# A change to a kernel

A Trainium2 kernel in Tile for eight cores. Each change is traced through the code before it is run; then its result is given, and at the end why.

## The inputs

From the reference program:

~~~python
kernel_name = 'mk_adj_ffn_d2_adj_r2_d70013'
~~~

The reference program's inputs, by name, type and shape, before any split over the cores:

~~~text
x: bfloat16 [128, 64, 128]
adj: bfloat16 [64, 64]
L0_gnn_W1: bfloat16 [128, 128]
L0_gnn_b1: bfloat16 [128]
L0_gnn_W2: bfloat16 [128, 128]
L0_gnn_b2: bfloat16 [128]
L0_ffn_Wg: bfloat16 [128, 8]
L0_ffn_bg: bfloat16 [8]
L0_ffn_W1: bfloat16 [8, 128, 512]
L0_ffn_b1: bfloat16 [8, 512]
L0_ffn_W2: bfloat16 [8, 512, 128]
L0_ffn_b2: bfloat16 [8, 128]
L1_gnn_Wg0: bfloat16 [128, 128]
L1_gnn_bg0: bfloat16 [128]
L1_gnn_Wg1: bfloat16 [128, 128]
L1_gnn_bg1: bfloat16 [128]
L1_gnn_Wih: bfloat16 [4, 512, 128]
L1_gnn_Whh: bfloat16 [4, 512, 128]
L1_gnn_bih: bfloat16 [4, 512]
L1_gnn_bhh: bfloat16 [4, 512]
L1_ffn_W1: bfloat16 [128, 512]
L1_ffn_b1: bfloat16 [512]
L1_ffn_Wg: bfloat16 [512, 8]
L1_ffn_bg: bfloat16 [8]
L1_ffn_Wd: bfloat16 [8, 512, 128]
L1_ffn_bd: bfloat16 [8, 128]
~~~

## The kernel

This version passes the check below. Parts that the changes do not touch are left out, as marked.

~~~python
import concourse.bass as bass
from concourse import mybir
F32 = mybir.dt.float32
BF = mybir.dt.bfloat16
F16 = mybir.dt.float16
I32 = mybir.dt.int32
A = mybir.AluOpType
AF = mybir.ActivationFunctionType
X = mybir.AxisListType.X
SC = 15.0
KP = 0.4
N = 64
F1 = 32
class Eig:
    def __init__(self, tc, adj, sb, ps, ps2, bg=None):
        self.tc, self.nc, self.adj, self.sb, self.ps, self.ps2 = tc, tc.nc, adj, sb, ps, ps2
        self.bg = bg
        self.cs = ps2
    def work(self, n=1):
        r = None
        for _ in range(n):
            if self.bg is not None:
                r = next(self.bg, None)
                if r is None:
                    self.bg = None
        return r
    def t(self, shape, dt=F32, name=None):
        pool = self.sb if name[:3] in ("st_", "ct_") or name == "e_TMP" else self.cs
        return pool.tile(shape, dt, name=name)
    def p(self, shape, tag, pool=None, dt=F32):
        tg, bufs = {"cps": ("A", 2), "ccp": ("B", 1), "sps": ("S", 1), "cnt1": ("N", 1), "warm": ("W", 1), "cnt": ("C", 2), "tr": ("C", 2)}[tag]
        t = self.ps.tile([128, 512], F32, name=tag, tag=tg, bufs=bufs)
        return t[0 : shape[0], 0 : shape[1]]
    def consts(self):
        nc = self.nc
        self.zb = self.t([128, 320], BF, name="c_zb")
        nc.vector.memset(self.zb[:], 0.0)
        self.mh = self.t([128, 1], name="c_mh")
        nc.vector.memset(self.mh[:], -0.5)
        ones = self.t([128, 128], name="c_ones")
        nc.vector.memset(ones[:], 1.0)
        idf = self.t([128, 128], name="c_idf")
        nc.gpsimd.affine_select(out=idf[:], in_=ones[:], pattern=[[-1, 128]], compare_op=A.is_equal, fill=0.0, base=0, channel_multiplier=1)
        idb = self.t([128, 128], BF, name="c_idb")
        nc.vector.tensor_copy(idb[:], idf[:])
        self.ones, self.idf, self.idb = ones, idf, idb
        rowi = self.t([128, 64], name="c_rowi")
        nc.gpsimd.iota(rowi[:], pattern=[[1, 64]], base=0, channel_multiplier=0, allow_small_or_imprecise_dtypes=True)
        pid = self.t([128, 1], name="c_pid")
        nc.gpsimd.iota(pid[:], pattern=[[0, 1]], base=0, channel_multiplier=1, allow_small_or_imprecise_dtypes=True)
        self.rowi, self.pidx = rowi, pid
        half = self.t([128, 64], name="c_half")
        nc.gpsimd.memset(half[:], 0.5)
        self.half = half
        self.mh64 = self.t([128, 64], name="c_mh64")
        nc.gpsimd.memset(self.mh64[:], -0.5)
        kp = self.t([128, 64], name="c_kp")
        kpi = self.t([128, 64], name="c_kpi")
        nc.vector.memset(kp[:], -1.0 / KP)
        nc.vector.memset(kp[:, 0:1], 1.0)
        nc.vector.memset(kpi[:], -KP)
        nc.vector.memset(kpi[:, 0:1], 1.0)
        z = self.t([128, 64], name="c_z")
        nc.vector.memset(z[:], 0.0)
        self.zero = z
        kps = self.t([128, 64], name="c_kps")
        kpis = self.t([128, 64], name="c_kpis")
        nc.vector.tensor_tensor_scan(kps[:], kp[:], z[:], 1.0, A.mult, A.add)
        nc.vector.tensor_tensor_scan(kpis[:], kpi[:], z[:], 1.0, A.mult, A.add)
        self.kps, self.kpis = kps, kpis
        sh = self.t([128, 128], BF, name="c_sh")
        nc.gpsimd.memset(sh[:], 0.0)
        nc.gpsimd.affine_select(out=sh[:], in_=sh[:], pattern=[[-1, 128]], compare_op=A.not_equal, fill=1.0, base=0, channel_multiplier=1)
        nc.gpsimd.affine_select(out=sh[:], in_=sh[:], pattern=[[-1, 128]], compare_op=A.not_equal, fill=-1.0, base=1, channel_multiplier=1)
        self.sh = sh
        fold = self.t([128, 64], BF, name="c_fold")
        nc.vector.tensor_tensor(out=fold[:], in0=idf[:, 0:64], in1=idf[:, 64:128], op=A.add)
        self.fold = fold
        rep = self.t([128, 128], BF, name="c_rep")
        nc.vector.memset(rep[:], 0.0)
        nc.vector.tensor_copy(rep[0:64, 0:64], idf[0:64, 0:64])
        nc.vector.tensor_copy(rep[0:64, 64:128], idf[0:64, 0:64])
        self.rep = rep
        jc = self.t([128, 1], name="c_jc")
        nc.vector.tensor_copy(jc[:], pid[:])
        nc.vector.tensor_scalar(jc[64:128, :], pid[64:128, :], -64.0, None, A.add)
        self.jc = jc
    def setup(self):
        nc = self.nc
        ab = self.ab
        af = self.t([64, 64], name="s_af")
        nc.vector.tensor_copy(af[:], ab[:])
        sps = self.p([128, 64], "cps")
        nc.tensor.matmul(sps[0:64, :], lhsT=ab[:], rhs=self.idb[0:64, 0:64], start=True, stop=False)
        nc.tensor.matmul(sps[0:64, :], lhsT=self.idb[0:64, 0:64], rhs=ab[:], start=False, stop=True)
        S = self.t([64, 64], name="s_S")
        rs = self.t([64, 1], name="s_rs")
        nc.vector.tensor_copy(S[:], sps[0:64, :])
        nc.vector.tensor_reduce(out=rs[:], in_=S[:], axis=X, op=A.add)
        dg = self.t([64, 1], name="s_dg")
        junk = self.t([64, 64], name="s_junk")
        nc.vector.tensor_tensor_reduce(out=junk[:], in0=af[:], in1=self.idf[0:64, 0:64], scale=1.0, scalar=0.0, op0=A.mult, op1=A.add, accum_out=dg[:])
        deg = self.t([64, 1], name="s_deg")
        nc.vector.tensor_tensor(out=deg[:], in0=rs[:], in1=dg[:], op=A.subtract)
        mask = self.t([64, 1], name="s_mask")
        nc.vector.tensor_scalar(mask[:], deg[:], 0.0, None, A.is_gt)
        degc = self.t([64, 1], name="s_degc")
        nc.vector.tensor_scalar(degc[:], deg[:], 1e-30, None, A.max)
        d = self.t([64, 1], name="s_d")
        nc.gpsimd.tensor_tensor(out=d[:], in0=degc[:], in1=self.mh[0:64, :], op=A.pow)
        nc.vector.tensor_tensor(out=d[:], in0=d[:], in1=mask[:], op=A.mult)
        self.filler(14)
        M1 = self.t([64, 64], name="s_M1")
        nc.vector.tensor_scalar(M1[:], S[:], d[:], SC / 2, A.mult, A.mult)
        mps = self.p([128, 64], "cps")
        nc.tensor.matmul(mps[0:64, :], lhsT=M1[:], rhs=self.idf[0:64, 0:64], start=True, stop=True)
        im = self.t([64, 1], name="s_im")
        nc.vector.tensor_scalar(im[:], mask[:], -SC, SC, A.mult, A.add)
        M = self.t([64, 64], name="s_M")
        nc.vector.tensor_scalar(M[:], mps[0:64, :], d[:], None, A.mult)
        nc.vector.scalar_tensor_tensor(out=M[:], in0=self.idf[0:64, 0:64], scalar=im[:], in1=M[:], op0=A.mult, op1=A.add)
        self.M = M
        self.filler(5)
        self.bound = (S, d, im)
    def grid(self):
        nc = self.nc
        S, d, im = self.bound
        ra = self.t([64, 1], name="s_ra")
        nc.vector.tensor_reduce(out=ra[:], in_=S[:], axis=X, op=A.add, apply_absolute_value=True)
        bn = self.t([64, 1], name="s_bn")
        nc.vector.scalar_tensor_tensor(out=bn[:], in0=ra[:], scalar=d[:], in1=d[:], op0=A.mult, op1=A.mult)
        nc.vector.tensor_scalar(bn[:], bn[:], 0.5 * SC * 1.0001, im[:], A.mult, A.add)
        self.bn = bn
    def grid_b(self):
        nc = self.nc
        bn = self.bn
        bps = self.p([128, 64], "cnt1")
        nc.tensor.matmul(bps[:], lhsT=bn[:].to_broadcast([64, 128]), rhs=self.idf[0:64, 0:64], start=True, stop=True)
        self.bps = bps
    def grid_c(self):
        nc = self.nc
        bps = self.bps
        bnd = self.t([128, 1], name="s_bnd")
        nc.vector.tensor_reduce(out=bnd[:], in_=bps[:], axis=X, op=A.max)
        nc.vector.tensor_scalar(bnd[:], bnd[:], KP, None, A.mult)
        self.bnd = bnd
        G = 128 * F1
        lam = self.t([128, F1], name="s_lam")
        nc.gpsimd.iota(lam[:], pattern=[[1, F1]], base=0, channel_multiplier=F1, allow_small_or_imprecise_dtypes=True)
        nc.vector.tensor_scalar(lam[:], lam[:], 2.0 / G, 1.0 / G - 1.0, A.mult, A.add)
        nc.vector.tensor_scalar(lam[:], lam[:], bnd[:], None, A.mult)
        self.lam1 = lam
        pb = self.t([128, F1], name="s_pb")
        nc.gpsimd.iota(pb[:], pattern=[[1, F1]], base=0, channel_multiplier=0, allow_small_or_imprecise_dtypes=True)
        nc.vector.tensor_scalar(pb[:], pb[:], 2.0 / (G * F1), 1.0 / (G * F1), A.mult, A.add)
        self.probe = pb
    def lanczos(self):
        nc = self.nc
        w = F1
        RC = self.t([64, 64], name="l_RC")
        AL = self.t([128, 64], name="l_AL")
        S = self.t([128, 64], name="l_S")
        IS = self.t([128, 64], name="l_IS")
        nal = self.t([128, 64], name="t_nal")
        b = self.t([128, 64], name="t_b")
        B = self.t([64, 64], name="l_B")
        nc.vector.tensor_copy(B[:], self.M[:])
        nc.vector.tensor_copy(RC[:, 0:1], self.idf[0:64, 0:1])
        R = [self.t([128, 64], name="l_R%d" % i) for i in range(2)]
        nc.vector.memset(R[0][:], 0.0)
        nc.vector.memset(R[0][:, 0:1], 1.0)
        nc.vector.memset(S[:, 0:1], KP * KP)
        nc.vector.memset(IS[:, 0:1], 1.0)
        junk = self.t([128, 64], name="l_junk")
        nac = [self.t([64, 1], name="l_nac%d" % i) for i in range(2)]
        rs = [self.t([64, 1], name="l_rs%d" % i) for i in range(2)]
        nc.gpsimd.memset(rs[1][:], 0.0)
        P = self.t([128, (N + 1) * w], name="st_Pa")
        Sg = self.t([128, (N + 1) * w], BF, name="ct_sa")
        Sp = self.t([128, N * w], BF, name="ct_pa")
        LA = [self.t([128, w], name="l_LA%d" % i) for i in range(2)]
        UU = [self.t([128, w], name="l_UU%d" % i) for i in range(2)]
        T2 = [self.t([128, w], name="l_T2%d" % i) for i in range(2)]
        v = lambda i: P[:, i * w : (i + 1) * w]
        nc.gpsimd.memset(v(0), 1.0)
        self.RC, self.AL, self.S, self.IS, self.nal, self.b = RC, AL, S, IS, nal, b
        CH = 8
        lu = None
        def grid_step(k):
            nc.scalar.activation(out=nal[:, k : k + 1], in_=AL[:, k : k + 1], func=AF.Copy, scale=-KP)
            la = LA[k % 2]
            nc.scalar.activation(out=la[:] if k else v(1), in_=self.lam1[:], func=AF.Identity, bias=nal[:, k : k + 1])
            if k > 0:
                nc.scalar.activation(out=b[:, k - 1 : k], in_=S[:, k : k + 1], func=AF.Copy, scale=IS[:, k - 1 : k])
                nc.scalar.activation(out=UU[k % 2][:], in_=v(k - 1), func=AF.Copy, scale=b[:, k - 1 : k])
                nc.gpsimd.tensor_tensor(out=T2[k % 2][:], in0=la[:], in1=v(k), op=A.mult)
                nc.gpsimd.tensor_tensor(out=v(k + 1), in0=T2[k % 2][:], in1=UU[k % 2][:], op=A.subtract)
            if k % CH == CH - 1:
                c = k - CH + 1
                a = c + 1 if c else 0
                nc.scalar.activation(out=Sg[:, a * w : (c + CH + 1) * w], in_=P[:, a * w : (c + CH + 1) * w], func=AF.Sign)
                nc.gpsimd.tensor_tensor(out=Sp[:, c * w : (c + CH) * w], in0=Sg[:, c * w : (c + CH) * w], in1=Sg[:, (c + 1) * w : (c + CH + 1) * w], op=A.mult)
        cnt = None
        def grid_count(c):
            for i in range(c, c + CH):
                nc.tensor.matmul(cnt[:], lhsT=self.idb[:], rhs=Sp[:, i * w : (i + 1) * w], start=(i == 0), stop=(i == N - 1))
        def lu_op():
            if lu is not None:
                next(lu, None)
        for k in range(N):
            if k == 34:
                lu = self.ludet()
            Rk, Rn = R[k % 2], R[(k + 1) % 2]
            if k > 0:
                sps = self.p([128, 1], "sps")
                nc.tensor.matmul(sps[:], lhsT=RC[:, k : k + 1].to_broadcast([64, 128]), rhs=RC[:, k : k + 1], start=True, stop=True)
                lu_op()
                nc.vector.reciprocal(IS[:, k : k + 1], sps[:])
                nc.scalar.activation(out=S[:, k : k + 1], in_=sps[:], func=AF.Copy, scale=KP * KP)
            cps = self.p([128, 64], "cps")
            nc.tensor.matmul(cps[:], lhsT=RC[:, k : k + 1].to_broadcast([64, 128]), rhs=B[:], start=True, stop=True)
            if k < N - 1:
                ccp = self.p([64, 1], "ccp")
                nc.tensor.matmul(ccp[:], lhsT=B[:], rhs=RC[:, k : k + 1], start=True, stop=True)
            lu_op()
            nc.vector.tensor_tensor_reduce(out=junk[:], in0=Rk[:], in1=cps[:], scale=IS[:, k : k + 1], scalar=0.0, op0=A.mult, op1=A.add, accum_out=AL[:, k : k + 1])
            if k < N - 1:
                nc.vector.scalar_tensor_tensor(out=nac[k % 2][:], in0=ccp[:], scalar=IS[0:64, k : k + 1], in1=rs[(k + 1) % 2][:], op0=A.mult, op1=A.subtract)
                nc.vector.scalar_tensor_tensor(out=RC[:, k + 1 : k + 2], in0=RC[:, k : k + 1], scalar=AL[0:64, k : k + 1], in1=ccp[:], op0=A.mult, op1=A.subtract)
                nc.vector.scalar_tensor_tensor(out=B[:], in0=Rk[0:64, :], scalar=nac[k % 2][:], in1=B[:], op0=A.mult, op1=A.subtract, reverse1=True)
                nc.vector.scalar_tensor_tensor(out=Rn[:], in0=Rk[:], scalar=AL[:, k : k + 1], in1=cps[:], op0=A.mult, op1=A.subtract)
                nc.scalar.activation(out=rs[k % 2][:], in_=RC[:, k : k + 1], func=AF.Copy, scale=IS[0:64, k : k + 1])
            if k == 0:
                self.grid()
            if k == 1:
                self.grid_b()
                self.grid_c()
            if k == 3:
                cnt = self.p([128, w], "cnt1")
                grid_step(0)
                grid_step(1)
            if k > 2:
                grid_step(k - 1)
            if k % CH == 3 and k > CH:
                grid_count(k - 3 - CH)
            busy = self.work() if k >= 4 else 0
            if k < N - 1:
                self.filler(4 if busy != 2 else 2)
        grid_step(N - 1)
        grid_count(N - CH)
        self.cnt1 = self.t([128, w], BF, name="e_cnt")
        nc.vector.tensor_scalar(self.cnt1[:], cnt[:], -0.5, 32.0, A.mult, A.add)
        self.lu = lu
    def filler(self, n):
        ps = self.p([128, 320], "warm")
        for _ in range(n):
            self.nc.tensor.matmul(ps[:], lhsT=self.zb[:, 0:128], rhs=self.zb[:], start=True, stop=True)
    def tables(self):
        nc = self.nc
        sqS = self.t([128, 64], name="t_sqS")
        nc.gpsimd.tensor_tensor(out=sqS[:], in0=self.IS[:], in1=self.mh64[:], op=A.pow)
        self.sqS = sqS
        tp = self.t([128, 64], name="t_tp")
        nc.gpsimd.tensor_tensor(out=tp[:], in0=self.kps[:], in1=self.IS[:], op=A.mult)
        self.tp = tp
    def sturm(self, lam, nal, b, w, name):
        nc = self.nc
        P = self.t([128, (N + 1) * w], name="st_P" + name)
        v = lambda i: P[:, i * w : (i + 1) * w]
        nc.vector.memset(v(0), 1.0)
        nc.vector.tensor_scalar(v(1), lam[:], nal[:, 0:1], None, A.add)
        tmp = [self.t([128, w], name="st_t%d_%s" % (i, name)) for i in range(2)]
        for i in range(1, N):
            for _ in range(2):
                next(self.lu, None)
            t = tmp[i % 2]
            nc.vector.scalar_tensor_tensor(out=t[:], in0=lam[:], scalar=nal[:, i : i + 1], in1=v(i), op0=A.add, op1=A.mult)
            nc.vector.scalar_tensor_tensor(out=v(i + 1), in0=v(i - 1), scalar=b[:, i - 1 : i], in1=t[:], op0=A.mult, op1=A.subtract, reverse1=True)
        return P
    def count(self, P, w, lhsT, name):
        nc = self.nc
        cps = self.p([128, w], "cnt")
        Sg = self.t([128, (N + 1) * w], BF, name="ct_s" + name)
        Sp = self.t([128, N * w], BF, name="ct_p" + name)
        CH = 16
        for c in range(0, N, CH):
            a = c + 1 if c else 0
            nc.scalar.activation(out=Sg[:, a * w : (c + CH + 1) * w], in_=P[:, a * w : (c + CH + 1) * w], func=AF.Sign)
            nc.vector.tensor_tensor(out=Sp[:, c * w : (c + CH) * w], in0=Sg[:, c * w : (c + CH) * w], in1=Sg[:, (c + 1) * w : (c + CH + 1) * w], op=A.mult)
            for i in range(c, c + CH):
                nc.tensor.matmul(cps[:], lhsT=lhsT, rhs=Sp[:, i * w : (i + 1) * w], start=(i == 0), stop=(i == N - 1))
        return cps
    def eigenvalues(self):
        nc = self.nc
        w = F1
        G = 128.0 * w
        cnt = self.cnt1
        E = self.t([128, 128], BF, name="e_E")
        c0 = self.t([128, 1], name="e_c0")
        nc.vector.tensor_copy(c0[:], cnt[:, 0:1])
        nc.vector.tensor_scalar(E[:, 0:64], self.rowi[:], c0[:], None, A.is_lt)
        nc.vector.tensor_scalar(E[:, 64:128], self.rowi[:], c0[:], None, A.is_lt)
        dps = self.p([128, w], "cnt")
        nc.tensor.matmul(dps[:], lhsT=self.sh[:], rhs=cnt[:], start=True, stop=True)
        D = self.t([128, w + 1], BF, name="e_D")
        nc.vector.memset(D[:, w : w + 1], 1.0)
        nc.vector.tensor_copy(D[:, 0:w], dps[:])
        rps = self.p([128, w + 1], "cnt")
        nc.tensor.matmul(rps[:], lhsT=E[:], rhs=D[:], start=True, stop=True)
        cm = self.t([128, w], name="e_cm")
# ... lines 311 to 316 left out
        F = 32
        lam = self.t([128, F], name="e_lam2")
        nc.vector.tensor_scalar(lam[:], self.probe[:], pos[:], self.bnd[:], A.add, A.mult)
        nal2 = self.t([128, 64], name="e_nal2")
        b2 = self.t([128, 64], name="e_b2")
# ... lines 322 to 324 left out
        nc.vector.tensor_copy(b2[64:128, 0:63], self.b[64:128, 62::-1])
        P2 = self.sturm(lam, nal2, b2, F, "b")
        c2 = self.count(P2, F, self.rep[:], "b")
        th = self.t([128, 1], name="e_th")
# ... lines 329 to 346 left out
        W = self.t([128, F], name="e_W")
# ... lines 348 to 351 left out
        lj = self.t([128, 1], name="e_lj")
        nc.vector.tensor_tensor_reduce(out=junk[:], in0=W[:], in1=lam[:], scale=1.0, scalar=0.0, op0=A.mult, op1=A.add, accum_out=lj[:])
        self.lj = lj
        PS = self.t([128, 64], name="e_PS")
        TMP = self.t([128, 64 * F], name="e_TMP")
# ... lines 357 to 359 left out
    def vectors(self):
        nc = self.nc
        PS = self.PS
# ... lines 363 to 386 left out
        C = self.t([64, 64], name="v_C")
# ... lines 388 to 390 left out
        V = self.t([64, 64], name="v_V")
# ... lines 392 to 399 left out
    def ludet(self):
# ... lines 401 to 403 left out
        W = self.t([32, 32], name="u_W")
        nc.gpsimd.tensor_tensor(out=W[:], in0=self.RC[0:32, 0:32], in1=rq[:], op=A.mult)
        for _ in range(14):
            yield 1
        rw = [self.t([32, 32], name="u_rw%d" % i) for i in range(2)]
        sc = [self.t([32, 4], name="u_sc%d" % i) for i in range(2)]
        DD = self.t([32, 2], name="u_DD")
        self.DD = DD
        for i in range(1, 32):
            r, s = rw[i % 2], sc[i % 2]
            nc.vector.stream_shuffle(r[:, i:32], W[:, i:32], [i] * 32)
            yield 1
            nc.vector.tensor_scalar(s[:, 0:1], r[:, i : i + 1], 0.0, 2.0, A.is_ge, A.mult)
            yield 1
            if i == 15:
                nc.vector.tensor_scalar(DD[:, 0:1], s[:, 0:1], -1.0, 1.0, A.mult, A.add)
# ... lines 420 to 422 left out
            nc.vector.scalar_tensor_tensor(out=s[:, 1:2], in0=s[:, 0:1], scalar=-1.0, in1=r[:, i : i + 1], op0=A.add, op1=A.add)
            yield 1
            nc.vector.reciprocal(s[:, 2:3], s[:, 1:2])
            yield 1
            nc.vector.scalar_tensor_tensor(out=s[:, 3:4], in0=W[:, i : i + 1], scalar=-1.0, in1=s[:, 2:3], op0=A.mult, op1=A.mult)
            yield 1
            nc.vector.scalar_tensor_tensor(out=W[:, i + 1 : 32], in0=r[:, i + 1 : 32], scalar=s[:, 3:4], in1=W[:, i + 1 : 32], op0=A.mult, op1=A.add)
            yield 1
    def signs(self):
        nc = self.nc
        V = self.V
        dps = self.p([64, 2], "cnt")
        nc.tensor.matmul(dps[:], lhsT=self.ones[0:32, 0:64], rhs=self.DD[:], start=True, stop=True)
        u = self.t([64, 4], name="g_u")
# ... lines 437 to 450 left out
    def transpose(self, src, name):
        nc = self.nc
        ps = self.p([64, 64], "tr")
        nc.tensor.matmul(ps[:], lhsT=src, rhs=self.idf[0:64, 0:64], start=True, stop=True)
        o = self.t([64, 64], name=name)
        nc.vector.tensor_copy(o[:], ps[:])
        return o
    def refine(self):
        nc = self.nc
        RT = self.transpose(self.RC[:], "r_RT")
        CT = self.transpose(self.C[:], "r_CT")
        ups = self.p([64, 64], "tr")
        nc.tensor.matmul(ups[:], lhsT=RT[:], rhs=CT[:], start=True, stop=True)
        U = self.t([64, 64], name="r_U")
# ... lines 465 to 467 left out
        UT = self.t([64, 64], name="r_UT")
# ... lines 469 to 471 left out
        MU = self.t([64, 64], name="r_MU")
        nc.vector.tensor_scalar(MU[:], mps[:], KP, None, A.mult)
        lps = self.p([64, 64], "tr")
        nc.tensor.matmul(lps[:], lhsT=self.lj[0:64, :].to_broadcast([64, 64]), rhs=self.idf[0:64, 0:64], start=True, stop=True)
# ... lines 476 to 490 left out
        E = self.t([64, 64], name="r_E")
# ... lines 492 to 501 left out
    def solve1(self):
        self.filler(8)
        self.setup()
        self.lanczos()
        self.work(1000)
    def solve2(self):
        self.tables()
        self.eigenvalues()
        for _ in self.lu:
            pass
        self.vectors()
        self.signs()
        return self.refine()
T = 8
def input_shard_spec():
    return {"x": (("core_a", "core_b", "hbm"), None, None)}
class Net:
    def __init__(self, tc, ins, out, sb, ps):
        self.tc, self.nc, self.ins, self.out, self.sb, self.ps = tc, tc.nc, ins, out, sb, ps
    def t(self, shape, dt=F32, name=None, bufs=None):
        tg = {"xh2": "xh", "xh3": "xh", "xh4": "xh", "xT": "zT", "zT2": "zT", "zT3": "zT", "xT2": "hT", "s_h1": "hT", "s_y1": "y", "z16b": "z16"}.get(name, name)
        pool = self.sb2 if name in ("H", "ev", "g_o", "xo", "z16", "z16b", "hT", "s_hv") else self.sb
        return pool.tile(shape, dt, name=name, tag=tg, bufs=bufs or 1)
    def pt(self, tag):
        return self.ps.tile([128, 512], F32, name="ps" + tag, tag=tag, bufs=2)
    def load(self):
        nc, ins = self.nc, self.ins
        self.eig = Eig(self.tc, ins["adj"], self.ep, self.ps, self.sb, None)
        self.eig.ab = self.t([64, 64], BF, name="s_ab")
        nc.sync.dma_start(out=self.eig.ab[:], in_=ins["adj"])
        X_ = self.t([128, T, 128], name="X")
        xb = self.t([128, T, 128], BF, name="xb")
# ... lines 534 to 576 left out
    def pre(self):
        nc = self.nc
        idb = self.eig.idb
        wwf = self.t([128, 2, 128], name="wwf")
        nc.gpsimd.tensor_copy(wwf[:], self.ww[:])
        yield 1
        c = self.pt("D")
        nc.tensor.matmul(c[:, 0:69], lhsT=self.cols[0:69, :], rhs=idb[0:69, 0:69], start=True, stop=True)
        col = self.t([128, 69], name="col")
        nc.scalar.copy(out=col[:], in_=c[:, 0:69])
        self.col = col
        self.lb = self.t([128, 16], name="lb")
        nc.gpsimd.tensor_tensor(out=self.lb[:], in0=col[:, 37:53], in1=col[:, 53:69], op=A.add)
        yield 1
        xh = self.t([128, T, 128], name="xh")
        for h in range(2):
            yield from self.ln(self.xb, xh, h, nc.gpsimd)
        xT = self.t([128, T * 128], name="xT")
        y = self.t([128, T, 128], name="y")
        for h in range(2):
            yield from self.tr32(xh, h, [(nc.scalar, xT)])
            p = self.pt("D")
            for t in range(4):
                tt = h * 4 + t
                nc.tensor.matmul(p[:, t * 128 : t * 128 + 128], lhsT=xT[:, tt * 128 : tt * 128 + 128], rhs=wwf[:, 0, :], start=True, stop=True)
                yield 2
            nc.scalar.copy(out=y[:, h * 4 : h * 4 + 4, :], in_=p[:].rearrange("p (t f) -> p t f", f=128))
            yield 1
        self.y, self.wwf, self.xh, self.xT = y, wwf, xh, xT
        self.gwf = self.t([128, 8], name="gwf")
        nc.gpsimd.tensor_copy(self.gwf[:], self.gw[:])
        self.wgf = self.t([128, 2, 128], name="wgf")
        nc.gpsimd.tensor_copy(self.wgf[:], self.wg[:])
        self.b2f = self.t([8, 2, 128], name="b2f")
        nc.gpsimd.tensor_copy(self.b2f[:], self.b2[:])
        ob = self.t([1, 128], BF, name="ob")
        nc.gpsimd.memset(ob[:], 1.0)
        self.ob = ob
        ab = self.eig.ab
        bd = self.t([128, 128], name="bda")
        nc.gpsimd.memset(bd[:], 0.0)
        p = self.pt("D")
        nc.tensor.matmul(p[0:64, 0:64], lhsT=ab[:], rhs=idb[0:64, 0:64], start=True, stop=True)
        nc.scalar.copy(out=bd[0:64, 0:64], in_=p[0:64, 0:64])
        nc.scalar.copy(out=bd[64:128, 64:128], in_=p[0:64, 0:64])
        self.bda = bd
        yield 1
        self.wT = []
        for nm, src in (("wihT", self.wih), ("whhT", self.whh)):
            o = self.t([128, 16, 128], BF, name=nm)
            for g in range(4):
                p = self.pt("D")
                for k in range(4):
                    nc.tensor.matmul(p[:, k * 128 : k * 128 + 128], lhsT=src[:, g * 4 + k, :], rhs=idb[:], start=True, stop=True)
                nc.scalar.copy(out=o[:, g * 4 : g * 4 + 4, :], in_=p[:].rearrange("p (t f) -> p t f", f=128))
                yield 1
            self.wT.append(o)
    def ln(self, x, xh, h, eng=None):
        nc = self.nc
        st = self.t([128, 4, 6], name="ln_st", bufs=2)
        mv = self.t([128, 4, 2], name="ln_mv", bufs=2)
        for t in range(4):
            nc.vector.bn_stats(out=st[:, t, :], in_=x[:, h * 4 + t, :])
            nc.vector.bn_aggr(out=mv[:, t, :], in_=st[:, t, :])
            yield 1
        rs = self.t([128, 4], name="ln_rs", bufs=2)
        nc.gpsimd.tensor_scalar(rs[:], mv[:, :, 1], 1e-5, None, A.add)
        nc.gpsimd.tensor_tensor(out=rs[:], in0=rs[:], in1=self.mhalf[:], op=A.pow)
        for t in range(4):
            (eng or nc.vector).tensor_scalar(xh[:, h * 4 + t, :], x[:, h * 4 + t, :], mv[:, t, 0:1], rs[:, t : t + 1], A.subtract, A.mult)
            yield 1
    def tr32(self, xh, h, outs):
        nc = self.nc
        p = self.pt("D")
        for t in range(4):
            nc.tensor.matmul(p[:, t * 128 : t * 128 + 128], lhsT=xh[:, h * 4 + t, :], rhs=self.eig.idf[:], start=True, stop=True)
            yield 2
        for eng, o in outs:
            if eng is nc.scalar:
                eng.copy(out=o[:, h * 512 : h * 512 + 512], in_=p[:])
            else:
                eng.tensor_copy(o[:, h * 512 : h * 512 + 512], p[:])
        yield 1
    def run(self, g):
        for _ in g:
            pass
    def gnn0(self, up, upT):
        nc = self.nc
        bu = self.t([128, 128], name="bu")
        but = self.t([128, 128], name="but")
        nc.gpsimd.memset(bu[:], 0.0)
        nc.gpsimd.memset(but[:], 0.0)
        nc.vector.tensor_copy(bu[0:64, 0:64], up)
        nc.scalar.copy(out=bu[64:128, 64:128], in_=up)
        nc.vector.tensor_copy(but[0:64, 0:64], upT)
        nc.scalar.copy(out=but[64:128, 64:128], in_=upT)
        hT = self.t([128, T * 128], name="xT2")
        o = self.t([128, T, 128], name="g_o")
        for h in range(2):
            p = self.pt("A")
            for t in range(4):
                nc.tensor.matmul(p[:, t * 128 : t * 128 + 128], lhsT=self.y[:, h * 4 + t, :], rhs=bu[:], start=True, stop=True)
            nc.scalar.activation(out=hT[:, h * 512 : h * 512 + 512], in_=p[:], func=AF.Relu, bias=self.col[:, 0:1])
        for h in range(2):
            p = self.pt("B")
            for t in range(4):
                tt = h * 4 + t
                nc.tensor.matmul(p[:, t * 128 : t * 128 + 128], lhsT=hT[:, tt * 128 : tt * 128 + 128], rhs=self.wwf[:, 1, :], start=True, stop=False)
                nc.tensor.matmul(p[:, t * 128 : t * 128 + 128], lhsT=self.ob[:], rhs=self.rows[:, 0, :], start=False, stop=True)
            nc.vector.tensor_copy(o[:, h * 4 : h * 4 + 4, :], p[:].rearrange("p (t f) -> p t f", f=128))
        for h in range(2):
# ... lines 688 to 692 left out
    def bias_acc(self, w, i):
        nc = self.nc
        wT = self.t([8, T * 128], name="wTt", bufs=1)
        for h in range(2):
            p = self.pt("D")
            for t in range(4):
                nc.tensor.matmul(p[0:8, t * 128 : t * 128 + 128], lhsT=w[:, h * 4 + t, :], rhs=self.eig.idf[:], start=True, stop=True)
            nc.scalar.copy(out=wT[:, h * 512 : h * 512 + 512], in_=p[0:8, :])
        for h in range(2):
# ... lines 702 to 707 left out
    def bc(self, ap):
        return ap.unsqueeze(2).to_broadcast([128, T, 8])
    def ffn0(self):
# ... lines 711 to 739 left out
        for e in range(8):
            H = self.t([128, 4, T * 128], F16, name="H", bufs=2)
# ... lines 742 to 757 left out
    def gnn1(self):
# ... lines 759 to 768 left out
        for l in range(2):
            for h in range(2):
# ... lines 771 to 777 left out
                for t in range(4):
                    nc.tensor.matmul(p[:, t * 128 : t * 128 + 128], lhsT=y[:, h * 4 + t, :], rhs=self.bda[:], start=True, stop=True)
                nc.scalar.activation(out=(hv if l else h1)[:, h * 512 : h * 512 + 512], in_=p[:], func=AF.Relu)
            src = h1
        self.hv = hv
    def lstm(self):
# ... lines 784 to 786 left out
        for p in range(1, 5):
            nw = 64 // p
            nb = 8 if p == 1 else 16
            for b0 in range(0, 16, nb):
                n = nb * nw
                c = None
                hh = None
                for t in range(p):
                    gs = []
                    for g in range(4):
                        if t == 0 and g == 1:
                            gs.append(None)
                            continue
                        ps = self.pt("ABCD"[g])
# ... lines 801 to 803 left out
                        if t > 0:
                            nc.tensor.matmul(ps[:, 0:n], lhsT=whh[:, (p - 1) * 4 + g, :], rhs=hh[:, 0:n], start=False, stop=True)
                        gt = self.t([128, 512], F16 if g != 2 else F32, name="lg%d" % g, bufs=2)
                        k = (p - 1) * 4 + g
                        nc.scalar.activation(out=gt[:, 0:n], in_=ps[:, 0:n], func=AF.Tanh if g == 2 else AF.Sigmoid, bias=self.lb[:, k : k + 1])
                        gs.append(gt)
                    cn = self.t([128, 512], name="lc", bufs=2)
                    nc.vector.tensor_tensor(out=cn[:, 0:n], in0=gs[0][:, 0:n], in1=gs[2][:, 0:n], op=A.mult)
                    if t > 0:
                        cf = self.t([128, 512], name="lcf", bufs=2)
                        nc.vector.tensor_tensor(out=cf[:, 0:n], in0=gs[1][:, 0:n], in1=c[:, 0:n], op=A.mult)
                        nc.vector.tensor_tensor(out=cn[:, 0:n], in0=cn[:, 0:n], in1=cf[:, 0:n], op=A.add)
                    c = cn
                    th = self.t([128, 512], F16, name="lth", bufs=2)
                    nc.scalar.activation(out=th[:, 0:n], in_=c[:, 0:n], func=AF.Tanh)
                    if t < p - 1:
                        hh = self.t([128, 512], F16, name="lhh", bufs=2)
                        nc.vector.tensor_tensor(out=hh[:, 0:n], in0=gs[3][:, 0:n], in1=th[:, 0:n], op=A.mult)
                    else:
                        o = hv[:, b0 : b0 + nb, p - 1 : (nw - 1) * p + p : p]
                        r = lambda a: a[:, 0:n].rearrange("q (b w) -> q b w", w=nw)
                        nc.vector.tensor_tensor(out=o, in0=r(gs[3]), in1=r(th), op=A.mult)
        for h in range(2):
            p = self.pt("A")
            for t in range(4):
                tt = h * 4 + t
                nc.tensor.matmul(p[:, t * 128 : t * 128 + 128], lhsT=self.hv[:, tt * 128 : tt * 128 + 128], rhs=self.eig.idb[:], start=True, stop=True)
            xs = self.X[:, h * 4 : h * 4 + 4, :]
            nc.vector.tensor_tensor(out=xs, in0=xs, in1=p[:].rearrange("p (t f) -> p t f", f=128), op=A.add)
    def ffn1(self):
# ... lines 834 to 838 left out
            self.run(self.tr32(xh, h, [(nc.vector, z16)]))
        H = self.t([128, 4, T * 128], F16, name="H", bufs=2)
        for c in range(4):
            for h in range(2):
                p = self.pt("A")
                nc.tensor.matmul(p[:], lhsT=self.fw1[:, c * 128 : c * 128 + 128], rhs=z16[:, h * 512 : h * 512 + 512], start=True, stop=True)
                nc.scalar.activation(out=H[:, c, h * 512 : h * 512 + 512], in_=p[:], func=AF.Gelu, bias=self.col[:, 33 + c : 34 + c])
        lp = self.pt("D")
        for t in range(T):
            for c in range(4):
                nc.tensor.matmul(lp[:, t * 8 : t * 8 + 8], lhsT=H[:, c, t * 128 : t * 128 + 128], rhs=self.fwg[:, c, :], start=(c == 0), stop=False)
            nc.tensor.matmul(lp[:, t * 8 : t * 8 + 8], lhsT=self.ob[:], rhs=self.r8[:, 1, :], start=False, stop=True)
        lg = self.t([128, T, 8], name="lgb")
        mx = self.t([128, T], name="mxb")
        lv = lp[:, 0:64].rearrange("p (t e) -> p t e", e=8)
        nc.vector.tensor_reduce(out=mx[:], in_=lv, axis=X, op=A.max)
        nc.vector.tensor_tensor(out=lg[:], in0=lv, in1=self.bc(mx[:]), op=A.subtract)
        th = self.t([128, T, 8], name="thb")
        nc.scalar.activation(out=th[:], in_=lg[:], func=AF.Tanh, scale=0.5)
        dn = self.t([128, T, 8], name="dnb")
        nc.vector.tensor_scalar(dn[:], th[:], -1.0, 1.0, A.mult, A.add)
        nc.vector.reciprocal(dn[:], dn[:])
        nc.vector.scalar_tensor_tensor(out=dn[:], in0=th[:], scalar=1.0, in1=dn[:], op0=A.add, op1=A.mult)
        sm = self.t([128, T], name="smb")
        nc.vector.tensor_reduce(out=sm[:], in_=dn[:], axis=X, op=A.add)
        nc.vector.reciprocal(sm[:], sm[:])
        w = self.t([128, T, 8], name="w_e2")
        nc.vector.tensor_scalar(w[:], lg[:], 0.0, None, A.is_ge)
        nc.vector.tensor_tensor(out=w[:], in0=w[:], in1=self.bc(sm[:]), op=A.mult)
        self.bias_acc(w, 1)
        for e in range(8):
            for h in range(2):
                p = self.pt("B")
                for t in range(4):
                    tt = h * 4 + t
                    for c in range(4):
                        nc.tensor.matmul(p[:, t * 128 : t * 128 + 128], lhsT=H[:, c, tt * 128 : tt * 128 + 128], rhs=self.wd[:, e, c, :], start=(c == 0), stop=(c == 3))
                for t in range(4):
                    tt = h * 4 + t
                    nc.vector.scalar_tensor_tensor(out=self.X[:, tt, :] if e < 7 else self.xo[:, tt, :], in0=p[:, t * 128 : t * 128 + 128], scalar=w[:, tt, e : e + 1], in1=self.X[:, tt, :], op0=A.mult, op1=A.add)
    def go(self):
        nc = self.nc
        self.ep = self.tc.tile_pool(name="ep", bufs=1)
        self.load()
        self.mhalf = self.t([128, 4], name="mhalf")
        nc.gpsimd.memset(self.mhalf[:], -0.5)
        self.eig.consts()
        self.eig.bg = self.pre()
        PS = lambda n: self.tc.tile_pool(name=n, bufs=2, space=bass.MemoryType.PSUM)
        with self.ep as self.eig.sb:
            with PS("ps1") as ps:
                self.ps = self.eig.ps = ps
                with self.man():
                    self.eig.solve1()
            ps2 = PS("ps2")
            self.ps = self.eig.ps = ps2.__enter__()
            with self.man():
                up, upT = self.eig.solve2()
        with self.tc.tile_pool(name="sb2", bufs=1) as self.sb2:
            self.rest(up, upT)
        ps2.__exit__(None, None, None)
    def rest(self, up, upT):
        nc = self.nc
        self.gnn0(up, upT)
        self.ffn0()
        self.gnn1()
        self.lstm()
        xo = self.t([128, T, 128], BF, name="xo")
        self.xo = xo
        self.ffn1()
        self.dbg()
        ev = self.t([128, 8, T * 128], BF, name="ev")
        mine = xo[:].rearrange("p t f -> p (t f)")
        with self.tc.collective(replica_groups=[list(range(8))], shared_outs=[ev[:]], sems=1) as cc:
            (recv,) = cc.sems
            cc.remote_dma_broadcast_einops(ev[:], mine, remote_sem=recv, repeat="R p f -> S p R f")
            cc.wait_inc(recv, 16, acquire=[ev[:]])
        ov = self.out.rearrange("(r t b) n f -> r (b n) t f", r=8, b=2)
        q = [nc.sync, nc.scalar, nc.gpsimd]
        for r in range(8):
            q[r % 2].dma_start(out=ov[r], in_=ev[:, r, :].rearrange("p (t f) -> p t f", f=128))
    def man(self):
        E = mybir.EngineType
        return self.tc.manual_schedule(engines={E.PE, E.DVE, E.Activation, E.Pool})
    def dbg(self):
        pass
def kernel(tc, ins, outs):
    nc = tc.nc
    with tc.tile_pool(name="sb", bufs=1) as sb:
        full = lambda v: v[tuple(slice(None) for _ in v.shape)]
        Net(tc, {k: full(v) for k, v in ins.items()}, full(outs[0]), sb, None).go()
~~~

## The check

Each version is built for the chip and then run in the instruction-level simulator with its race detector on. The run must end, and the outputs must be finite and agree with the reference within bounds. A version can fail by a data race, a semaphore race, a deadlock, NaN or inf, wrong values, a read of memory that it has not written, or a refusal by the build. The simulator fills memory that was never written with NaN and refuses most reads of bytes that still belong to an earlier tile. Tile gives a tile its slot at its first write; tiles of one tag take their slots in the order in which the code first writes them, while other ready work may be reordered; a deadlock over slots is found when the kernel is built.

## Change 1, to the kernel above

~~~diff
--- before.py
+++ after.py
@@ -1,3 +1,4 @@
+import itertools
 import concourse.bass as bass
 from concourse import mybir
 F32 = mybir.dt.float32
@@ -125,35 +126,36 @@
     def grid(self):
         nc = self.nc
         S, d, im = self.bound
+        G = 128 * F1
         ra = self.t([64, 1], name="s_ra")
+        bn = self.t([64, 1], name="s_bn")
+        bnd = self.t([128, 1], name="s_bnd")
+        lam0 = self.t([128, F1], name="s_lam0")
+        lam = self.t([128, F1], name="s_lam")
+        pb = self.t([128, F1], name="s_pb")
+        nc.gpsimd.iota(lam0[:], pattern=[[1, F1]], base=0, channel_multiplier=F1, allow_small_or_imprecise_dtypes=True)
+        nc.gpsimd.iota(pb[:], pattern=[[1, F1]], base=0, channel_multiplier=0, allow_small_or_imprecise_dtypes=True)
+        nc.gpsimd.tensor_scalar(lam0[:], lam0[:], 2.0 / G, 1.0 / G - 1.0, A.mult, A.add)
+        nc.gpsimd.tensor_scalar(pb[:], pb[:], 2.0 / (G * F1), 1.0 / (G * F1), A.mult, A.add)
+        self.probe = pb
         nc.vector.tensor_reduce(out=ra[:], in_=S[:], axis=X, op=A.add, apply_absolute_value=True)
-        bn = self.t([64, 1], name="s_bn")
-        nc.vector.scalar_tensor_tensor(out=bn[:], in0=ra[:], scalar=d[:], in1=d[:], op0=A.mult, op1=A.mult)
-        nc.vector.tensor_scalar(bn[:], bn[:], 0.5 * SC * 1.0001, im[:], A.mult, A.add)
-        self.bn = bn
-    def grid_b(self):
-        nc = self.nc
-        bn = self.bn
+        yield 1
+        nc.gpsimd.tensor_tensor(out=bn[:], in0=ra[:], in1=d[:], op=A.mult)
+        nc.gpsimd.tensor_tensor(out=bn[:], in0=bn[:], in1=d[:], op=A.mult)
+        nc.gpsimd.tensor_scalar(bn[:], bn[:], 0.5 * SC * KP * 1.0001, None, A.mult)
+        nc.gpsimd.tensor_scalar(im[:], im[:], KP, None, A.mult)
+        nc.gpsimd.tensor_tensor(out=bn[:], in0=bn[:], in1=im[:], op=A.add)
+        yield 1
+        yield 1
         bps = self.p([128, 64], "cnt1")
         nc.tensor.matmul(bps[:], lhsT=bn[:].to_broadcast([64, 128]), rhs=self.idf[0:64, 0:64], start=True, stop=True)
-        self.bps = bps
-    def grid_c(self):
-        nc = self.nc
-        bps = self.bps
-        bnd = self.t([128, 1], name="s_bnd")
+        yield 2
         nc.vector.tensor_reduce(out=bnd[:], in_=bps[:], axis=X, op=A.max)
-        nc.vector.tensor_scalar(bnd[:], bnd[:], KP, None, A.mult)
+        yield 1
         self.bnd = bnd
-        G = 128 * F1
-        lam = self.t([128, F1], name="s_lam")
-        nc.gpsimd.iota(lam[:], pattern=[[1, F1]], base=0, channel_multiplier=F1, allow_small_or_imprecise_dtypes=True)
-        nc.vector.tensor_scalar(lam[:], lam[:], 2.0 / G, 1.0 / G - 1.0, A.mult, A.add)
-        nc.vector.tensor_scalar(lam[:], lam[:], bnd[:], None, A.mult)
+        nc.vector.tensor_scalar(lam[:], lam0[:], bnd[:], None, A.mult)
         self.lam1 = lam
-        pb = self.t([128, F1], name="s_pb")
-        nc.gpsimd.iota(pb[:], pattern=[[1, F1]], base=0, channel_multiplier=0, allow_small_or_imprecise_dtypes=True)
-        nc.vector.tensor_scalar(pb[:], pb[:], 2.0 / (G * F1), 1.0 / (G * F1), A.mult, A.add)
-        self.probe = pb
+        yield 1
     def lanczos(self):
         nc = self.nc
         w = F1
@@ -201,6 +203,8 @@
                 nc.scalar.activation(out=Sg[:, a * w : (c + CH + 1) * w], in_=P[:, a * w : (c + CH + 1) * w], func=AF.Sign)
                 nc.gpsimd.tensor_tensor(out=Sp[:, c * w : (c + CH) * w], in0=Sg[:, c * w : (c + CH) * w], in1=Sg[:, (c + 1) * w : (c + CH + 1) * w], op=A.mult)
         cnt = None
+        gs = gc = 0
+        self.lam1 = None
         def grid_count(c):
             for i in range(c, c + CH):
                 nc.tensor.matmul(cnt[:], lhsT=self.idb[:], rhs=Sp[:, i * w : (i + 1) * w], start=(i == 0), stop=(i == N - 1))
@@ -230,24 +234,28 @@
                 nc.vector.scalar_tensor_tensor(out=B[:], in0=Rk[0:64, :], scalar=nac[k % 2][:], in1=B[:], op0=A.mult, op1=A.subtract, reverse1=True)
                 nc.vector.scalar_tensor_tensor(out=Rn[:], in0=Rk[:], scalar=AL[:, k : k + 1], in1=cps[:], op0=A.mult, op1=A.subtract)
                 nc.scalar.activation(out=rs[k % 2][:], in_=RC[:, k : k + 1], func=AF.Copy, scale=IS[0:64, k : k + 1])
-            if k == 0:
-                self.grid()
-            if k == 1:
-                self.grid_b()
-                self.grid_c()
-            if k == 3:
-                cnt = self.p([128, w], "cnt1")
-                grid_step(0)
-                grid_step(1)
-            if k > 2:
-                grid_step(k - 1)
-            if k % CH == 3 and k > CH:
-                grid_count(k - 3 - CH)
-            busy = self.work() if k >= 4 else 0
+            if self.lam1 is not None and gs < k:
+                if gs == 0:
+                    cnt = self.p([128, w], "cnt1")
+                grid_step(gs)
+                gs += 1
+                if gs < k and k % 2:
+                    grid_step(gs)
+                    gs += 1
+            fill = 4
+            if gs >= CH * (gc + 1) + 2:
+                grid_count(CH * gc)
+                gc += 1
+                fill = 3
+            busy = self.work()
             if k < N - 1:
-                self.filler(4 if busy != 2 else 2)
-        grid_step(N - 1)
-        grid_count(N - CH)
+                self.filler({2: fill - 2, 3: fill - 3}.get(busy, fill))
+        while gs < N:
+            grid_step(gs)
+            gs += 1
+        while gc < N // CH:
+            grid_count(CH * gc)
+            gc += 1
         self.cnt1 = self.t([128, w], BF, name="e_cnt")
         nc.vector.tensor_scalar(self.cnt1[:], cnt[:], -0.5, 32.0, A.mult, A.add)
         self.lu = lu
@@ -629,7 +637,7 @@
                 for k in range(4):
                     nc.tensor.matmul(p[:, k * 128 : k * 128 + 128], lhsT=src[:, g * 4 + k, :], rhs=idb[:], start=True, stop=True)
                 nc.scalar.copy(out=o[:, g * 4 : g * 4 + 4, :], in_=p[:].rearrange("p (t f) -> p t f", f=128))
-                yield 1
+                yield 3
             self.wT.append(o)
     def ln(self, x, xh, h, eng=None):
         nc = self.nc
@@ -637,6 +645,8 @@
         mv = self.t([128, 4, 2], name="ln_mv", bufs=2)
         for t in range(4):
             nc.vector.bn_stats(out=st[:, t, :], in_=x[:, h * 4 + t, :])
+            yield 1
+        for t in range(4):
             nc.vector.bn_aggr(out=mv[:, t, :], in_=st[:, t, :])
             yield 1
         rs = self.t([128, 4], name="ln_rs", bufs=2)
@@ -883,7 +893,7 @@
         self.mhalf = self.t([128, 4], name="mhalf")
         nc.gpsimd.memset(self.mhalf[:], -0.5)
         self.eig.consts()
-        self.eig.bg = self.pre()
+        self.eig.bg = itertools.chain(self.eig.grid(), self.pre())
         PS = lambda n: self.tc.tile_pool(name=n, bufs=2, space=bass.MemoryType.PSUM)
         with self.ep as self.eig.sb:
             with PS("ps1") as ps:
~~~

### Trace

1. The diff in order.
- `import itertools` is added.
- `grid`, `grid_b` and `grid_c` become one generator, `grid`. It adds tile `s_lam0` [128,32] fp32, moves most arithmetic to Pool, scales `im` in place, and still uses PSUM tag N ("cnt1") for `bps`.
- `lanczos` gains counters `gs`, `gc` and `self.lam1 = None`. The fixed schedule of `grid_step` and `grid_count` becomes counter driven, and the filler count depends on `fill` and `busy`. Two drain loops follow the main loop.
- `pre` yields 3 instead of 1 in the `wihT`/`whhT` loop.
- `ln` splits the `bn_stats` and `bn_aggr` loops and adds 4 yields per call.
- `go` sets `bg` to `itertools.chain(self.eig.grid(), self.pre())`.

2. Generator start. Does `S, d, im = self.bound` run before `setup` sets it? A generator body runs only at its first `next`, which comes from `work()` in `lanczos`. `solve1` calls `self.setup()` first, and `setup` does not call `work`. `self.p` then takes `self.ps`, already set to the entered "ps1" pool in `go`. `self.bound` exists by then.

3. Trips of `work()` through `grid`.
- k=0: both iotas, the Pool scalings, `tensor_reduce` into `ra`.
- k=1: the five Pool operations on `bn` and `im`.
- k=2: resumes after the second yield and reaches the third, with no instruction.
- k=3: the `bps` matmul, yield 2.
- k=4: the reduction into `bnd`.
- k=5: `lam` is written and `self.lam1` set.
- k=6: `grid` ends and the chain runs `pre` up to its first yield in the same `next`.

So `lam0` and `pb` are written before any read, and `bnd` before `lam`.

4. Legality of the Pool operations. `lam0`, `pb`, `ra`, `d`, `bn` and `im` are all SBUF tiles; the only PSUM read in `grid` is `nc.vector.tensor_reduce(... in_=bps[:] ...)`. The Trainium skill's PSUM page says GpSimd cannot touch PSUM, and here it does not. Each Pool operation works partition by partition, with input and output starting at partition 0, so of the partitions that Pool wrote, each core consumes those it wrote itself. Tile also tracks these dependences.

5. Arithmetic. Previously `bn = ra*d*d*0.5*SC*1.0001 + im`, with KP applied after the maximum. Now KP multiplies both terms; since KP=0.4 is positive, the maximum scales the same way. `im` is overwritten in place: does anything need the old value? The printed reader is the `scalar_tensor_tensor` on `M` in `setup`, earlier in program order and a tracked access. `self.bound` has no other printed consumer. `lam` is the same affine map times `bnd`, and `pb` keeps its formula. No value shift beyond rounding.

6. PSUM tags. In "ps1" the tags are A 2, B 1, S 1, N 1, W 1 and D 2, which is 8 banks. Tag N has one slot. Can `cnt` collide with `bps`? `cnt` is created at k=6, once `lam1` is set, after the k=4 reduction that last reads `bps`. Its first write is the first `grid_count`. The slot passes in written order, so neither a cycle nor a shared bank arises.

7. Counter trips, with `gs` after each k:
- k=6: 1; k=7: 3; k=8: 4; k=9: 6; k=10: 7; k=11: 9; k=12: 10; k=13: 12; k=14: 13; k=15: 15; k=16: 16; k=17: 17, since the second test 17<17 fails.
- From then on `gs` equals k, so step k-1 runs at k.

`grid_step(j)` reads `AL[:, j]`, `S[:, j]`, `IS[:, j-1]`, `v(j)` and `v(j-1)`. With j<k all have been written. Two steps in one trip alternate `LA`, `UU` and `T2` by parity, and reuse is tracked. After k=63, `gs`=63, and `while gs < N` runs `grid_step(63)`, using `AL[:, 63]` written at k=63.

8. Counts. The test `gs >= CH*(gc+1)+2` fires at k=12 (10), 18, 26, 34, 42, 50 and 58. Chunk c of `Sp` is written inside `grid_step(8c+7)`, so `gs` is at least 8c+8 by then and the margin of 2 covers it. Chunk 7 would need 66, so the drain loop issues it after `grid_step(63)`. All 64 matmuls go to `cnt` in ascending order, `start` only at i=0 and `stop` only at i=63. Other matmuls in between write other banks, so the zero-region rule of the Trainium skill's PSUM page does not clear this sum. `cnt` is rebound in the enclosing function and `grid_count` reads that closure, so it sees the tile, not `None`.

9. Background length. `pre` now yields 2 + 24 + 20 + 1 + 8 = 55 times, at k=6 to 60. The 3-valued ones are numbers 48 to 55, at k=53 to 60. `work(1000)` would drain any rest. At exhaustion `busy` is None and `.get` returns `fill`.

10. Filler at its extreme. At k=58 `fill` is 3 and `busy` is 3, so `self.filler(0)` runs: it calls `self.p([128, 320], "warm")` and issues no matmul. Could this tile block tag W, which has one slot? A slot is given at the first write, and this tile is never written or read, so it claims none. The k=59 filler then takes the slot once the k=57 tile is released. Whether the builder objects to a tile without accessors is not shown by the printed lines; no read of it exists.

11. `ln` split. All four `bn_stats` into `st[:, t, :]` now precede the four `bn_aggr`. Each `mv[:, t, :]` is still written before `rs` reads `mv[:, :, 1]`. Tags `ln_st` and `ln_mv` have two slots, and one call finishes before the next begins. The `bn_stats` and `bn_aggr` are all on DVE in written order, with tracked dependences.

12. Cross-engine order. Under `manual_schedule` each engine follows code order, and every new dependence points backward in it: `bn` on Pool at k=1 to PE at k=3, `bps` to DVE at k=4, `lam` on DVE at k=5 to ACT at k=6. No cycle forms. SBUF grows by one 128-byte-per-partition tile.

13. Weighing. No fault was met. The riskiest access is `cnt` taking over the single N bank from `bps`, closed by `self.lam1 is not None`, which becomes true only after the reduction. The remaining doubt is the accessor-less warm tile at k=58. The forecast is a pass.

Verdict before the run: it passes the check (chance of passing: 80 in 100).

### Result

The version passed the check.

## Why change 1 passed

A near version read memory that it had not written, or went out of bounds:

~~~text
concourse.bass_interp.WorkerFailure: Worker process crashed during simulation: 1 (exit code 1), 2 (exit code 1), 3 (exit code 1), 4 (exit code 1), 5 (exit code 1), 6 (exit code 1), 7 (exit code 1), 8 (exit code 1)
Worker 1 raised RuntimeError: Attempt to read data for sbuf tensor ct_pa_287 (id: 70) accessed memory that's uninitialized
(The other workers' errors are in this exception's `raised`, and on stderr.)
~~~

From that version to this one:

~~~diff
--- before.py
+++ after.py
@@ -244,7 +244,9 @@
                     gs += 1
             fill = 4
-            if k % CH == 3 and k > CH:
-                grid_count(k - 3 - CH)
-            busy = self.work() if k >= 4 else 0
+            if gs >= CH * (gc + 1) + 2:
+                grid_count(CH * gc)
+                gc += 1
+                fill = 3
+            busy = self.work()
             if k < N - 1:
                 self.filler({2: fill - 2, 3: fill - 3}.get(busy, fill))
@@ -252,6 +254,7 @@
             grid_step(gs)
             gs += 1
-            if gs % CH == 0:
-                grid_count(gs - CH)
+        while gc < N // CH:
+            grid_count(CH * gc)
+            gc += 1
         self.cnt1 = self.t([128, w], BF, name="e_cnt")
         nc.vector.tensor_scalar(self.cnt1[:], cnt[:], -0.5, 32.0, A.mult, A.add)
~~~

The easiest place to break was the read of `Sp` by `grid_count`. `grid_step` now starts only once `self.lam1` is set, so the iteration number k no longer tells how much of `Sp` exists. Chunk c of `Sp` is written inside `grid_step(8c+7)`, so `gs` must be at least 8c+8. The line `if gs >= CH * (gc + 1) + 2:` demands 8c+10, whatever the start.

The near version kept `if k % CH == 3 and k > CH:` together with `self.work() if k >= 4 else 0`. There `grid` takes k=4 to 9 to set `lam1`; `grid_step(0)` runs at k=10, and at k=11 `gs` reaches only 3. `grid_count(0)` then issues matmuls on columns of `ct_pa` that nothing has written, and the message names `ct_pa_287` as uninitialized. The rule, from the check and the message, is that plain matmuls such as these may not read never-written bytes.

In this version `work()` runs from k=0, so `gs` is 9 at k=11, and the gate first fires at k=12 with `gs`=10. The earlier start alone would also have covered chunk 0 at k=11 (not run); the gate makes it independent of that start. In the original kernel the fixed schedule protected the read: `grid_step(0)` ran at k=3 and `grid_step(k - 1)` followed each trip.

On a chip. No chip run of this version is shown, and a pass in the simulator leaves that open.

The trace in hindsight. The forecast was right. Step 8 decided it: chunk c needs `gs` of 8c+8 and the gate asks 8c+10; the recount gives firings at k=12, 18, 26, 34, 42, 50, 58. Step 13 misranked: it named "`cnt` taking over the single N bank" as the riskiest access, while the near version failed on `Sp`, which step 8 had closed.

Recounts agree: `gs` is 9 at k=11 and 17 at k=17, `pre` yields 55 times, and `filler(0)` falls at k=58. Step 10 left open how the builder takes an accessor-less tile; the pass settles that the build accepts it. Step 5 rested partly on printed consumers only of `im`; the pass fits it.

To carry over. When a producer loop moves from fixed iterations to a start that depends on a generator, check that each consumer is gated on the producer's counter rather than the outer loop index, and count both for the first chunk.
